# A change to a kernel

A Trainium2 kernel in raw Bass. Each change is traced through the code before it is run; then its result is given, and at the end why.

## The inputs

From the reference program:

~~~python
kernel_name = 'mk_adj_preln_d2_adj_r2_6acee7'
_drawn_inputs = setup_inputs
def setup_inputs(seed: int=0):
    np.random.seed(seed)
    _w = jnp.asarray
    def _rec_inputs():
        import jax
        import jax.numpy as jnp
        _gk = jax.random.key(seed)
        x = -0.006082 + 1.001 * jax.random.normal(jax.random.fold_in(_gk, 1), (8192, 64), jnp.float32)
        _a = jax.random.bernoulli(jax.random.fold_in(_gk, 2), 0.00195312, (8192, 8192))
        adj = _a.astype(jnp.int32)
        return (x, adj)
    x, adj = _rec_inputs()
    def _L0_gnn_setup():
        import jax, jax.numpy as jnp
        import numpy as np
        ALPHA = 0.2
        NEG_INF = -9000000000000000.0
        key = jax.random.key(seed)
        k1, k2, k3, k4 = jax.random.split(key, 4)
        N, F_IN, F_OUT = (512, 64, 64)
        h = jax.random.normal(k1, (N, F_IN), dtype=jnp.float32)
        adj = jax.random.randint(k2, (N, N), 0, 2, dtype=jnp.int32)
        lim_W = 1.414 * np.sqrt(6.0 / (F_IN + F_OUT))
        W = jax.random.uniform(k3, (F_IN, F_OUT), minval=-lim_W, maxval=lim_W, dtype=jnp.float32)
        lim_a = 1.414 * np.sqrt(6.0 / (2 * F_OUT + 1))
        a = jax.random.uniform(k4, (2 * F_OUT, 1), minval=-lim_a, maxval=lim_a, dtype=jnp.float32)
        return {'h': h, 'adj': adj, 'W': W, 'a': a}
    _L0_gnn_all = _L0_gnn_setup()
    _L0_gnn_in = {k: v for k, v in _L0_gnn_all.items() if k in ('W', 'a')}
    del _L0_gnn_all
    def _L1_gnn_setup():
        import jax, jax.numpy as jnp
        import numpy as np
        N = 8192
        D = 64
        key = jax.random.key(seed)
        k1, k2, k3 = jax.random.split(key, 3)
        x = jax.random.normal(k1, (N, D), dtype=jnp.float32)
        adj_mat = jax.random.randint(k2, (N, N), 0, 2, dtype=jnp.int32)
        U = jax.random.normal(k3, (D, D), dtype=jnp.float32)
        return {'x': x, 'adj_mat': adj_mat, 'U': U}
    _L1_gnn_all = _L1_gnn_setup()
    _L1_gnn_in = {k: v for k, v in _L1_gnn_all.items() if k in ('U',)}
    del _L1_gnn_all
    return {'x': x, 'adj': adj, 'L0_gnn_W': _L0_gnn_in['W'], 'L0_gnn_a': _L0_gnn_in['a'], 'L1_gnn_U': _L1_gnn_in['U']}
def setup_inputs(seed=0):
    import zlib
    import numpy as np
    out = dict(_drawn_inputs(seed))
    spreads = {}
    factors = {}
    for name, (base, spread) in spreads.items():
        noise = np.random.default_rng([zlib.crc32(name.encode()), seed]).standard_normal(out[name].shape)
        drawn = base * np.exp(spread * noise) if base else spread * noise
        out[name] = jnp.asarray(drawn.astype(out[name].dtype))
    for name, factor in factors.items():
        out[name] = (out[name] * factor).astype(out[name].dtype)
    return out
~~~

## The kernel

This version passes the check below. Parts that the changes do not touch are left out, as marked.

~~~python
from contextlib import ExitStack
import concourse.bass as bass
from concourse import mybir
P = 128
N = 8192
D = 64
NB = N // P
B = 4
NS = NB // B
UNIT = 2048
UB = N // UNIT
UT = UNIT // P
NU = NB * UB
US = B * UB
SLOTS = 12
BODY = SLOTS * UB
LAG = US + 8
NL = NU + LAG
DX = D + 1
VW = 2 * DX
QR = 3
GT = 2
HW = D + 1 + D
GW = GT * HW
STAGE = 4
EPS = 1e-5
SLOPE = 0.2
LOW = 2.0 ** 11
VMAX = 2.0 ** 14
HSCALE = 2.0 ** 11
# ... lines 31 to 36 left out
ALU = mybir.AluOpType
ACT = mybir.ActivationFunctionType
AX = mybir.AxisListType
def build(nc, x, adj, W, a, U, x1_dram, t_dram, out):
    with ExitStack() as ctx:
        signals = {}
        def sb(name, shape, dt):
            return ctx.enter_context(nc.sbuf_tensor(name, shape, dt))
        def sem(name):
            if name not in signals:
                signals[name] = ctx.enter_context(nc.semaphore(name))
            return signals[name]
        ring = sb("adj_ring", [P, SLOTS * N], F8)
        tb = sb("t_rows", [P, N], F32)
        V = sb("V", [P, NB, 2 * VW], F16)
        acc = sb("sums", [P, NB, DX], F32)
        Q = sb("coded", [P, QR, UNIT], BF16)
        M = sb("masks", [P, 2, 2, UNIT], BF16)
# ... lines 55 to 62 left out
        ns = sb("neg_s", [P, NB], F32)
        alpha = sb("alpha", [P, NB], F32)
        beta = sb("beta", [P, NB], F32)
        ident = sb("ident", [P, P], BF16)
        identf = sb("identf", [P, P], F32)
        UTx = sb("UT_blocks", [P, P], F32)
        meanW = sb("mean_Wh", [P, D], F32)
        cst = sb("consts", [P, 16], F32)
        m56, neg_T, neg_T2, g_inv, t_max = (cst[:, i:i + 1] for i in range(5))
        def over(start, parts, *shape):
            size = 4
            for n in shape:
                size *= n
            flat = ring[0:parts, start:start + size].bitcast(F32)
            if len(shape) == 2:
                flat = flat.rearrange("p (a b) -> p a b", a=shape[0])
            if len(shape) == 3:
                flat = flat.rearrange("p (a b c) -> p a b c", a=shape[0], b=shape[1])
            return flat
        xs = over(4 * N, P, NB, D)
        sq = over(6 * N, P, NB, D)
        hT = over(6 * N, P, NB // 2, P)
        Wh = over(8 * N, P, NB, D + 2)
        vt = [over(4 * N, P, 2, UT, DX), over(6 * N, P, 2, UT, DX)]
        at = 8 * N + 4 * NB * (D + 2)
        e1, e2, z, v0, v1, v2, v3, hsum = (over(at + 256 * i, P, NB) for i in range(8))
        at += 8 * 256
        Wx = over(at, P, 2 * (D + 2))
        WT2, UU = over(at + 576, D, P), over(at + 1088, D, P)
        a12, Wsq, tT = over(at + 1600, D, 2), over(at + 1664, D, D), over(at + 1920, D, P)
        ones, hs2 = over(at + 2432, P, P), over(at + 2944, P, P)
        tm, stT = over(at + 3456, P, 1), over(at + 3460, 1, 1)
        x1s = over(4 * N, P, NB, D)
        outs = over(6 * N, P, NB, D)
# ... lines 97 to 99 left out
        psT = ctx.enter_context(nc.psum_tensor("psT", [P, 4, 512], F32))
        psA = ctx.enter_context(nc.psum_tensor("psA", [P, 2, 512], F32))
        psL = ctx.enter_context(nc.psum_tensor("psL", [P, 2, 512], F32))
# ... lines 103 to 107 left out
        added = sem("added")
        landed = [sem(f"adj_landed{i}") for i in range(SLOTS)]
        def after(eng, signal, count):
            if not isinstance(count, int) or count > 0:
                eng.wait_ge(signal, count)
        def place(lap, r):
            lap, r = lap + r // BODY, r % BODY
            return lap, r, lap * BODY + r, lap * SLOTS + r // UB, lap * (BODY // US) + r // US
        def columns(v, lo, hi, width):
            return v[:, lo:hi].unsqueeze(2).broadcast_to([P, hi - lo, width])
        def groups(k, n):
            return [(g, slice(n // k * g, n // k * (g + 1))) for g in range(k)]
        block = ctx.enter_context(nc.Block())
        @block.sync
        def _(sp):
            xg = x.rearrange("(g b p) d -> g p b d", p=P, g=4)
            with nc.allow_non_contiguous_dma(reason="128 numbers"):
                sp.dma_start(a12, a.rearrange("(t f) o -> f (t o)", t=2)).then_inc(sem("w_landed"), 16)
            sp.wait_ge(sem("i_zeros"), 2)
            sp.dma_start(Wx[0:D, 0:D], W).then_inc(sem("w_landed"), 16)
            sp.dma_start(Wx[D:P, D + 2:2 * D + 2], W).then_inc(sem("w_landed"), 16)
            sp.dma_start(xs[:, 0:16, :], xg[0]).then_inc(sem("x_landed0"), 16)
            sp.dma_start(xs[:, 32:48, :], xg[2]).then_inc(sem("x_landed2"), 16)
            sp.dma_start(UU[:, 0:D], U).then_inc(sem("u_landed"), 16)
            sp.dma_start(UU[:, D:P], U).then_inc(sem("u_landed"), 16)
            sp.wait_ge(sem("i_tT"), 1)
            sp.dma_start(t_dram, tT).then_inc(sem("t_stored"), 16)
            sp.wait_ge(sem("t_stored"), 16)
            for c in range(UB):
# ... lines 137 to 157 left out
        def _(pool):
            def load(n):
                slot = n % SLOTS
                pool.dma_start(ring[:, slot * N:(slot + 1) * N], adj[n * P:(n + 1) * P, :],
                               max_dma_last_dim=8192).then_inc(landed[slot], 16)
            pool.memset(UTx[:], 0.0).then_inc(sem("i_zeros"), 1)
            load(0)
            pool.memset(ident[:], 0.0).then_inc(sem("i_zero"), 1)
            pool.memset(identf[:], 0.0).then_inc(sem("i_zero"), 1)
            pool.wait_ge(sem("i_zero"), 2)
            for m in (ident, identf):
                pool.affine_select(out=m[:], in_=m[:], compare_op=ALU.not_equal, fill=1.0, base=0,
                                   pattern=[[-1, P]], channel_multiplier=1).then_inc(sem("i_ident"), 1)
            for n in range(1, B):
                load(n)
            pool.memset(acc[:], 0.0).then_inc(added, 1)
            pool.memset(h2[:], HSCALE).then_inc(sem("i_h2"), 1)
            for g in (1, 3):
                bl = slice(16 * g, 16 * g + 16)
                pool.wait_ge(sem("i_mean"), g + 1)
                pool.tensor_tensor(xs[:, bl, :], xs[:, bl, :], columns(v1, bl.start, bl.stop, D),
                                   ALU.subtract).then_inc(sem("i_xc_pool"), 1)
            pool.wait_ge(sem("i_rstd"), 1)
            bl = slice(48, 64)
            pool.tensor_tensor(xs[:, bl, :], xs[:, bl, :], columns(v3, bl.start, bl.stop, D),
                               ALU.mult).then_inc(sem("i_h3"), 1)
            pool.wait_ge(sem("i_ev"), 2)
            for c in range(4):
                tiles = slice(UT * c, UT * c + UT)
                if c >= 2:
                    pool.wait_ge(sem("v_lo"), 2 * (c - 1))
                pool.tensor_tensor(vt[c % 2][:, 1, :, 0:D], Wh[:, tiles, 0:D],
                                   columns(v2, tiles.start, tiles.stop, D), ALU.mult).then_inc(sem("v_t2"), 1)
            pool.wait_ge(sem("i_done_dve"), 1)
            pool.wait_ge(sem("i_done_act"), 1)
            for n in range(B, SLOTS):
                load(n)
            def add(j):
                for g in (2 * j, 2 * j + 1):
                    ct = GT * (g % (NB // GT))
                    st = stage[:, g % STAGE]
                    pool.wait_ge(stage_ready, g + 1)
                    pool.wait_ge(added, 1 + 2 * max(0, g - NB // GT + 1))
                    pool.tensor_tensor(acc[:, ct:ct + GT, :], acc[:, ct:ct + GT, :], st[:, :, 0:DX],
                                       ALU.add).then_inc(added, 1)
# ... lines 203 to 206 left out
            def over_d(v):
                return v.unsqueeze(2).broadcast_to([P, B, D])
            def post(s, k):
                def need(name):
                    pool.wait_ge(sem(name), s + 1)
# ... lines 212 to 305 left out
        def _(dve):
            def need(name, count=1):
                dve.wait_ge(sem(name), count)
            def guess(y, v, half, done, count=0):
                i32 = mybir.dt.int32
                dve.tensor_scalar(y.bitcast(i32), v.bitcast(i32), 1, None,
                                  ALU.logical_shift_right).then_inc(sem(half), 1)
                need(half, count + 1)
                dve.tensor_scalar(y.bitcast(i32), y.bitcast(i32), -1.0, 1597463007.0, ALU.mult,
                                  ALU.add).then_inc(sem(done), 1)
            def rsqrt(y, v, tmp, name):
                guess(y, v, name + "_half", name)
                for i in range(3):
                    need(name, 3 * i + 1)
                    dve.scalar_tensor_tensor(out=tmp, in0=y, scalar=-0.5, in1=y, op0=ALU.mult,
                                             op1=ALU.mult).then_inc(sem(name), 1)
                    need(name, 3 * i + 2)
                    dve.tensor_tensor(tmp, tmp, v, ALU.mult).then_inc(sem(name), 1)
                    need(name, 3 * i + 3)
                    dve.scalar_tensor_tensor(out=y, in0=tmp, scalar=1.5, in1=y, op0=ALU.add,
                                             op1=ALU.mult).then_inc(sem(name), 1)
            dve.memset(Wx, 0.0).then_inc(sem("i_zeros"), 1)
            dve.memset(m56, -ONE8).then_inc(sem("i_m56"), 1)
            dve.memset(ones, 1.0).then_inc(sem("i_ones"), 1)
            for g, bl in groups(4, NB):
                need(f"x_landed{g}", 16)
                dve.tensor_reduce(v0[:, bl], xs[:, bl, :], AX.X, ALU.add).then_inc(sem("i_sum"), 1)
                need("i_sum", g + 1)
                dve.tensor_scalar(v1[:, bl], v0[:, bl], 1 / D, None, ALU.mult).then_inc(sem("i_mean"), 1)
                if g % 2 == 0:
                    need("i_mean", g + 1)
                    dve.tensor_tensor(xs[:, bl, :], xs[:, bl, :], columns(v1, bl.start, bl.stop, D),
                                      ALU.subtract).then_inc(sem("i_xc_dve"), 1)
            need("i_ps_WT")
            dve.tensor_copy(WT2[:, 0:D], psA[0:D, 0, 0:D]).then_inc(sem("i_WT"), 1)
            dve.tensor_copy(WT2[:, D:P], psA[0:D, 0, 0:D]).then_inc(sem("i_WT"), 1)
            dve.tensor_tensor(Wsq, Wx[0:D, 0:D], Wx[0:D, 0:D], ALU.mult).then_inc(sem("i_Wsq"), 1)
            for g, bl in groups(4, NB):
                need("i_sq", g + 1)
                dve.tensor_reduce(v2[:, bl], sq[:, bl, :], AX.X, ALU.add).then_inc(sem("i_sumsq"), 1)
            need("i_sumsq", 4)
            dve.tensor_scalar(v2, v2, 1 / D, EPS, ALU.mult, ALU.add).then_inc(sem("i_var"), 1)
            need("i_var")
            rsqrt(v3, v2, v0, "i_rstd_step")
            need("i_rstd_step", 10)
            dve.tensor_copy(v1, v3).then_inc(sem("i_rstd"), 1)
            for g, bl in groups(4, NB):
                if g < 3:
                    dve.tensor_tensor(xs[:, bl, :], xs[:, bl, :], columns(v3, bl.start, bl.stop, D),
                                      ALU.mult).then_inc(sem("i_h"), 1)
            need("i_ps_UT")
            dve.tensor_copy(UTx[0:D, 0:D], psL[0:D, 0, 0:D]).then_inc(sem("i_UT"), 1)
            dve.tensor_copy(UTx[D:P, D:P], psL[D:P, 0, 0:D]).then_inc(sem("i_UT"), 1)
            need("i_ps_Wa")
            dve.tensor_copy(Wx[0:D, D:D + 2], psA[0:D, 1, 0:2]).then_inc(sem("i_Wa"), 1)
            dve.tensor_copy(Wx[D:P, 2 * D + 2:2 * D + 4], psA[D:P, 1, 0:2]).then_inc(sem("i_Wa"), 1)
            i32 = mybir.dt.int32
            need("i_ps_norm")
            dve.tensor_reduce(t_max, psL[:, 1, 0:D], AX.X, ALU.max).then_inc(sem("i_g"), 1)
            need("i_g", 1)
            dve.tensor_scalar(t_max, t_max, 1e-30, None, ALU.max).then_inc(sem("i_g"), 1)
# ... lines 367 to 370 left out
                              ALU.add).then_inc(sem("i_g"), 1)
            need("i_g", 4)
            dve.tensor_scalar(g_inv, g_inv, 1 / 8.5, None, ALU.mult).then_inc(sem("i_g"), 1)
            for g in range(0, 16, 2):
                need("i_ps_Wh", g + 1)
                dve.tensor_copy(Wh[:, 4 * g:4 * g + 4, :].rearrange("p b n -> p (b n)"),
                                psA[:, 0, 0:4 * (D + 2)]).then_inc(sem("i_Wh_even"), 1)
            need("i_Wh_even", 8)
            need("i_Wh_odd", 8)
            dve.tensor_reduce(tm, Wh[:, :, D + 1], AX.X, ALU.max).then_inc(sem("i_tm"), 1)
            need("i_ps_tm")
            dve.tensor_reduce(stT, psL[0:1, 1, 0:P], AX.X, ALU.max).then_inc(sem("i_stT"), 1)
            need("i_ps_tT")
            dve.tensor_copy(tT, psL[0:D, 0, 0:P]).then_inc(sem("i_tT"), 1)
            dve.tensor_scalar(ns[:], Wh[:, :, D], -1.0, None, ALU.mult).then_inc(sem("i_neg_s"), 1)
            need("i_ps_T")
            dve.tensor_scalar(neg_T, psL[:, 1, 0:1], -1.0, None, ALU.mult).then_inc(sem("i_neg_T"), 1)
            dve.tensor_scalar(neg_T2, psL[:, 1, 0:1], -SLOPE, None, ALU.mult).then_inc(sem("i_neg_T"), 1)
            dve.tensor_copy(t_max, psL[:, 1, 0:1]).then_inc(sem("i_tmax"), 1)
            need("i_tmax")
            dve.tensor_scalar(z, Wh[:, :, D], t_max, 1.0 - SLOPE, ALU.add, ALU.mult).then_inc(sem("i_z"), 1)
            need("i_z")
            dve.tensor_scalar(alpha[:], z, 0.0, None, ALU.min).then_inc(sem("i_z_alpha"), 1)
            dve.tensor_scalar(beta[:], z, -1.0, 0.0, ALU.mult, ALU.min).then_inc(sem("i_z_beta"), 1)
            def coded(lap, r):
                lap, r, u, n, _ = place(lap, r)
                slot, c = r // UB, r % UB
                if c == 0:
                    dve.wait_ge(landed[slot], 16 * (lap + 1))
                if isinstance(u, int) and u < UB:
                    need(f"tb_landed{u}", 16)
                after(dve, t_ready, u - QR + 1)
                dve.scalar_tensor_tensor(
                    out=Q[:, r % QR, :], in0=tb[:, UNIT * c:UNIT * c + UNIT], scalar=ns[:, bass.ds(n, 1)],
                    in1=ring[:, slot * N + UNIT * c:slot * N + UNIT * (c + 1)].bitcast(U8),
                    op0=ALU.is_gt, op1=ALU.add).then_inc(q_ready, 1)
            def mask2(lap, r):
                lap, r, u, _, _ = place(lap, r)
                dve.wait_ge(m1_ready, u + 1)
                dve.tensor_scalar(M[:, r % 2, 1, :], pT[r % 2], ONE8, None,
                                  ALU.is_equal).then_inc(m2_ready, 1)
# ... lines 412 to 428 left out
                    guess(rstd, var, "d_half", "d_guess", s)
            need("i_e", 2)
            need("i_g", 5)
            dve.tensor_scalar(v1, e1, g_inv, VMAX * LOW, ALU.mult, ALU.mult).then_inc(sem("i_ev"), 1)
            dve.tensor_scalar(v2, e2, g_inv, VMAX * LOW, ALU.mult, ALU.mult).then_inc(sem("i_ev"), 1)
            need("i_ev", 2)
            need("i_neg_s")
            for c in range(4):
                tiles = slice(UT * c, UT * c + UT)
                buf = vt[c % 2]
                if c >= 2:
                    need("v_lo", 2 * (c - 1))
                for k, e in enumerate((e1, e2)):
                    dve.tensor_scalar(buf[:, k, :, D], e[:, tiles], VMAX * LOW, None, ALU.mult).then_inc(sem("v_te"), 1)
                dve.tensor_tensor(buf[:, 0, :, 0:D], Wh[:, tiles, 0:D], columns(v1, tiles.start, tiles.stop, D),
                                  ALU.mult).then_inc(sem("v_t1"), 1)
                if c == 1:
                    coded(0, 0)
                if c == 3:
                    coded(0, 1)
                for k in range(2):
                    need("v_hi", 2 * c + k + 1)
                    need(("v_t1", "v_t2")[k], c + 1)
                    need("v_te", 2 * c + 2)
                    dve.scalar_tensor_tensor(out=V[:, tiles, VW * k + DX:VW * k + VW],
                                             in0=V[:, tiles, VW * k:VW * k + DX], scalar=-LOW, in1=buf[:, k],
                                             op0=ALU.mult, op1=ALU.add).then_inc(sem("v_lo"), 1)
            def unit(lap, r, ahead=True, post_too=True):
                if ahead:
                    coded(lap, r + 2)
                mask2(lap, r)
                if post_too:
                    post(lap, r)
            need("i_hsum", 8)
            dve.tensor_reduce(v0[:, 0:1], hsum[:, 0:8], AX.X, ALU.add).then_inc(sem("i_htotal"), 1)
            need("i_htotal")
            dve.tensor_scalar(hs2, ones, v0[:, 0:1], None, ALU.mult).then_inc(sem("i_hs2"), 1)
            for r in range(BODY):
                unit(0, r, post_too=r >= US)
                if r == 1:
                    need("i_ps_mean")
                    dve.tensor_scalar(e1, psL[:, 0, 0:D], g_inv, 1 / N, ALU.mult, ALU.mult).then_inc(sem("i_mean_even"), 1)
                    dve.tensor_scalar(e2, psL[:, 0, D + 2:2 * D + 2], g_inv, 1 / N, ALU.mult,
                                      ALU.mult).then_inc(sem("i_mean_odd"), 1)
                    need("i_mean_even")
                    need("i_mean_odd")
                    dve.tensor_tensor(meanW[:], e1, e2, ALU.add).then_inc(sem("i_done_dve"), 1)
            with dve.Fori(1, NU // BODY) as lap:
                for r in range(BODY):
                    unit(lap, r)
# ... lines 479 to 509 left out
        def _(act):
            def need(name, count=1):
                act.wait_ge(sem(name), count)
            def wh_out(g):
                need("i_ps_Wh", g + 1)
                act.activation(Wh[:, 4 * g:4 * g + 4, :].rearrange("p b n -> p (b n)"),
                               psA[:, 1, 0:4 * (D + 2)], ACT.Copy).then_inc(sem("i_Wh_odd"), 1)
            xg = x.rearrange("(g b p) d -> g p b d", p=P, g=4)
            for g in (1, 3):
                act.dma_start(xs[:, 16 * g:16 * g + 16, :], xg[g]).then_inc(sem(f"x_landed{g}"), 16)
            for g, bl in groups(4, NB):
                need(("i_xc_dve", "i_xc_pool")[g % 2], g // 2 + 1)
                act.activation(sq[:, bl, :], xs[:, bl, :], ACT.Square).then_inc(sem("i_sq"), 1)
            for g in range(8):
                need("i_ps_hT", g + 1)
                if g == 0:
                    need("i_sumsq", 4)
                act.activation(hT[:, 4 * g:4 * g + 4, :].rearrange("p b n -> p (b n)"), psT[:, g % 4, :],
                               ACT.Relu, accum_out=hsum[:, g:g + 1]).then_inc(sem("i_hsum"), 1)
                if g:
                    wh_out(2 * g - 1)
            wh_out(15)
            need("i_neg_T", 2)
            act.activation(e1, Wh[:, :, D + 1], ACT.Exp, bias=neg_T).then_inc(sem("i_e"), 1)
            act.activation(e2, Wh[:, :, D + 1], ACT.Exp, bias=neg_T2, scale=SLOPE).then_inc(sem("i_e"), 1)
            for c in range(4):
                tiles = slice(UT * c, UT * c + UT)
                for k in range(2):
                    need(("v_t1", "v_t2")[k], c + 1)
                    need("v_te", 2 * c + 2)
                    act.activation(V[:, tiles, VW * k:VW * k + DX], vt[c % 2][:, k], ACT.Copy,
                                   scale=1 / LOW).then_inc(sem("v_hi"), 1)
            need("i_z_beta")
            act.activation(alpha[:], alpha[:], ACT.Exp).then_inc(sem("i_alpha"), 1)
            act.activation(beta[:], beta[:], ACT.Exp).then_inc(sem("i_done_act"), 1)
            need("i_m56")
            need("i_alpha")
            need("i_done_act")
            def mask1(lap, r):
                _, r, u, _, _ = place(lap, r)
                after(act, l1_done, u - 1)
                act.wait_ge(t_ready, u + 1)
                act.activation(M[:, r % 2, 0, :], pT[r % 2], ACT.Relu, bias=m56).then_inc(m1_ready, 1)
            def scaled(lap, r):
# ... lines 554 to 567 left out
            def post(lap, r):
                s, k = place(lap, r)[4] - 1, r % US
                if k == 2:
                    need("p_hp", s + 1)
                    act.activation(p2[:], p1[:], ACT.Relu, scale=-1.0).then_inc(sem("a_neg"), 1)
                    need("a_neg", s + 1)
                    act.activation(p3, p2[:], ACT.Exp, scale=-1.0).then_inc(sem("a_exp"), 1)
                if k == 5:
                    need("p_sq", s + 1)
                    act.activation(p1[:], p1[:], ACT.Relu, scale=HSCALE).then_inc(sem("a_relu"), 1)
            def unit(lap, r, first=False):
                mask1(lap, r)
                if r % UB == 0 and not (first and r == 0):
                    scaled(lap, r)
                if not first or r > LAG:
                    staged(lap, r)
                if not first or r >= US:
                    post(lap, r)
            for r in range(BODY):
                unit(0, r, first=True)
            with act.Fori(1, NU // BODY) as lap:
                for r in range(BODY):
                    unit(lap, r)
            for r in range(NU % BODY):
# ... lines 592 to 604 left out
        def _(pe):
            def need(name, count=1):
                pe.wait_ge(sem(name), count)
            need("i_ident", 2)
            need("w_landed", 48)
            pe.transpose(psA[0:D, 0, 0:D], Wx[0:D, 0:D], identf[0:D, 0:D]).then_inc(sem("i_ps_WT"), 1)
            need("i_WT", 2)
            pe.matmul(psA[:, 1, 0:2], WT2, a12, start=True, stop=True).then_inc(sem("i_ps_Wa"), 1)
# ... lines 613 to 615 left out
            need("u_landed", 32)
            pe.transpose(psL[:, 0, 0:D], UU, identf[0:D, 0:D]).then_inc(sem("i_ps_UT"), 1)
            def h_transposed(g):
                if g % 2 == 0:
                    need(*(("i_h", g // 2 + 1) if g < 6 else ("i_h3", 1)))
                after(pe, sem("i_hsum"), g - 3)
                for i in range(4):
                    last = pe.transpose(psT[:, g % 4, P * i:P * i + P],
                                        xs[:, 8 * g + 2 * i:8 * g + 2 * i + 2, :].rearrange("p b d -> p (b d)"),
                                        identf[:])
                last.then_inc(sem("i_ps_hT"), 1)
            h_transposed(0)
            for g in range(16):
                if g % 2 == 0:
                    if g < 14:
                        h_transposed(g // 2 + 1)
                    need("i_hsum", g // 2 + 1)
                if g == 0:
                    need("i_Wa", 2)
                if g >= 2:
                    need("i_Wh_odd" if g % 2 else "i_Wh_even", (g - 2) // 2 + 1)
                for i in range(2):
                    last = pe.matmul(psA[:, g % 2, i * 2 * (D + 2):(i + 1) * 2 * (D + 2)], hT[:, 2 * g + i, :], Wx,
                                     start=True, stop=True, skip_group_check=True)
                last.then_inc(sem("i_ps_Wh"), 1)
            need("i_tm")
            need("i_g", 1)
            pe.transpose(psL[0:1, 1, 0:P], tm, identf[:]).then_inc(sem("i_ps_tm"), 1)
            need("i_UT", 2)
            pe.transpose(psL[0:D, 0, 0:P], Wh[:, :, D + 1], identf[:]).then_inc(sem("i_ps_tT"), 1)
            need("i_stT")
            pe.matmul(psL[:, 1, 0:1], ones[0:1, :], stT, start=True, stop=True).then_inc(sem("i_ps_T"), 1)
            def transposes(lap, r):
                _, r, u, _, _ = place(lap, r)
                pe.wait_ge(q_ready, u + 1)
                after(pe, m2_ready, u - 1)
                for i in range(UT):
                    last = pe.transpose(pT[r % 2][:, P * i:P * i + P], Q[:, r % QR, P * i:P * i + P], ident[:])
                last.then_inc(t_ready, 1)
            def attend(lap, r, first):
                _, r, u, n, _ = place(lap, r)
                c = r % UB
                if c == 0:
                    after(pe, att_ready, 2 * (n - 1))
                if first and r < UB:
                    need("v_lo", 2 * (r + 1))
                pe.wait_ge(m2_ready, u + 1)
                for i in range(UT):
                    for k in range(2):
# ... lines 665 to 670 left out
            def sums_wait(lap, r):
                _, r, u, _, s = place(lap, r)
                if r % US == 0:
                    need("h2_ready", s + 1)
                    need("i_done_dve")
                last = NU - US if isinstance(u, int) else NU
                after(pe, stage_ready, min(2 * u, 2 * last) if isinstance(u, int) else 2 * u)
                if isinstance(u, int):
# ... lines 679 to 692 left out
            def unit(lap, r, first=False, ahead=True):
                if ahead:
                    transposes(lap, r + 1)
                two = not first or r >= LAG
                if two:
                    sums_wait(lap, r - LAG)
                attend(lap, r, first)
                if two:
                    sums(lap, r - LAG)
            transposes(0, 0)
            for r in range(BODY):
                unit(0, r, first=True)
                if r == 0:
                    need("i_hs2")
                    need("i_tT")
                    pe.matmul(psL[:, 0, 0:2 * (D + 2)], hs2, Wx, start=True, stop=True).then_inc(sem("i_ps_mean"), 1)
            with pe.Fori(1, NU // BODY) as lap:
                for r in range(BODY):
                    unit(lap, r)
# ... lines 712 to 737 left out
INPUTS = ["x", "adj", "L0_gnn_W", "L0_gnn_a", "L1_gnn_U"]
def kernel(**inputs):
# ... lines 740 to 744 left out
    for name in INPUTS:
        arrays[name] = np.ascontiguousarray(inputs[name])
        args.append(nc.dram_tensor(name, arrays[name].shape, mybir.dt.from_np(arrays[name].dtype),
                                   kind="ExternalInput").ap())
    x1_dram = nc.dram_tensor("x1_dram", (N, D), F32, kind="Internal").ap()
    t_dram = nc.dram_tensor("t_dram", (NB, P), F32, kind="Internal").ap()
    out = nc.dram_tensor("out", (N, D), F32, kind="ExternalOutput").ap()
# ... lines 752 to 754 left out
~~~

## The check

Each version is built for the chip and then run in the instruction-level simulator with its race detector on. The run must end, and the outputs must be finite and agree with the reference within bounds. A version can fail by a data race, a semaphore race, a deadlock, NaN or inf, wrong values, a read of memory that it has not written, or a refusal by the build. The simulator fills memory that was never written with NaN and refuses most reads of bytes that still belong to an earlier tile. The race detector takes semaphore waits and drains, with what follows from them, as order. Queue order serves between TensorE's matmuls and transposes, except in the row-tile case below; on another engine it does not order a compute instruction's write after an earlier compute instruction's read, whatever the distance. It also counts as data races, when nothing orders them, two engines on one PSUM bank and 32-partition quadrant, reads included; two matmuls from different row tiles of one tiling mode into one bank and quadrant; and two Pool instructions in which different Q7 cores both read or both write the same 16 partitions, the cores being counted from each operand's start partition. A wait on an engine's compute instruction covers its earlier compute instructions. Most reads of SBUF or PSUM bytes last written under another tensor's name are refused, padding included.

## Change 1, to the kernel above

~~~diff
--- before.py
+++ after.py
@@ -80,17 +80,17 @@
                 flat = flat.rearrange("p (a b c) -> p a b c", a=shape[0], b=shape[1])
             return flat
         xs = over(4 * N, P, NB, D)
-        sq = over(6 * N, P, NB, D)
         hT = over(6 * N, P, NB // 2, P)
+        sq = acc[:, :, 0:D]
         Wh = over(8 * N, P, NB, D + 2)
         vt = [over(4 * N, P, 2, UT, DX), over(6 * N, P, 2, UT, DX)]
         at = 8 * N + 4 * NB * (D + 2)
-        e1, e2, z, v0, v1, v2, v3, hsum = (over(at + 256 * i, P, NB) for i in range(8))
-        at += 8 * 256
+        e1, e2, z, total0, mean0, var0, rstd0, s0, t0, ev1, ev2, rs1, rs2 = (over(at + 256 * i, P, NB) for i in range(13))
+        at += 13 * 256
         Wx = over(at, P, 2 * (D + 2))
         WT2, UU = over(at + 576, D, P), over(at + 1088, D, P)
         a12, Wsq, tT = over(at + 1600, D, 2), over(at + 1664, D, D), over(at + 1920, D, P)
-        ones, hs2 = over(at + 2432, P, P), over(at + 2944, P, P)
+        ones, mean_col = over(at + 2432, P, P), over(at + 2944, D, P)
         tm, stT = over(at + 3456, P, 1), over(at + 3460, 1, 1)
         x1s = over(4 * N, P, NB, D)
         outs = over(6 * N, P, NB, D)
@@ -121,12 +121,12 @@
         @block.sync
         def _(sp):
             xg = x.rearrange("(g b p) d -> g p b d", p=P, g=4)
-            with nc.allow_non_contiguous_dma(reason="128 numbers"):
-                sp.dma_start(a12, a.rearrange("(t f) o -> f (t o)", t=2)).then_inc(sem("w_landed"), 16)
+            sp.dma_start(xs[:, 0:16, :], xg[0]).then_inc(sem("x_landed0"), 16)
             sp.wait_ge(sem("i_zeros"), 2)
             sp.dma_start(Wx[0:D, 0:D], W).then_inc(sem("w_landed"), 16)
             sp.dma_start(Wx[D:P, D + 2:2 * D + 2], W).then_inc(sem("w_landed"), 16)
-            sp.dma_start(xs[:, 0:16, :], xg[0]).then_inc(sem("x_landed0"), 16)
+            with nc.allow_non_contiguous_dma(reason="128 numbers"):
+                sp.dma_start(a12, a.rearrange("(t f) o -> f (t o)", t=2)).then_inc(sem("w_landed"), 16)
             sp.dma_start(xs[:, 32:48, :], xg[2]).then_inc(sem("x_landed2"), 16)
             sp.dma_start(UU[:, 0:D], U).then_inc(sem("u_landed"), 16)
             sp.dma_start(UU[:, D:P], U).then_inc(sem("u_landed"), 16)
@@ -161,37 +161,45 @@
                 pool.dma_start(ring[:, slot * N:(slot + 1) * N], adj[n * P:(n + 1) * P, :],
                                max_dma_last_dim=8192).then_inc(landed[slot], 16)
             pool.memset(UTx[:], 0.0).then_inc(sem("i_zeros"), 1)
-            load(0)
             pool.memset(ident[:], 0.0).then_inc(sem("i_zero"), 1)
             pool.memset(identf[:], 0.0).then_inc(sem("i_zero"), 1)
             pool.wait_ge(sem("i_zero"), 2)
-            for m in (ident, identf):
+            for m in (identf, ident):
                 pool.affine_select(out=m[:], in_=m[:], compare_op=ALU.not_equal, fill=1.0, base=0,
                                    pattern=[[-1, P]], channel_multiplier=1).then_inc(sem("i_ident"), 1)
-            for n in range(1, B):
+            for n in range(B):
                 load(n)
-            pool.memset(acc[:], 0.0).then_inc(added, 1)
             pool.memset(h2[:], HSCALE).then_inc(sem("i_h2"), 1)
             for g in (1, 3):
                 bl = slice(16 * g, 16 * g + 16)
                 pool.wait_ge(sem("i_mean"), g + 1)
-                pool.tensor_tensor(xs[:, bl, :], xs[:, bl, :], columns(v1, bl.start, bl.stop, D),
+                pool.tensor_tensor(xs[:, bl, :], xs[:, bl, :], columns(mean0, bl.start, bl.stop, D),
                                    ALU.subtract).then_inc(sem("i_xc_pool"), 1)
-            pool.wait_ge(sem("i_rstd"), 1)
-            bl = slice(48, 64)
-            pool.tensor_tensor(xs[:, bl, :], xs[:, bl, :], columns(v3, bl.start, bl.stop, D),
-                               ALU.mult).then_inc(sem("i_h3"), 1)
-            pool.wait_ge(sem("i_ev"), 2)
-            for c in range(4):
+            def v_product(c):
                 tiles = slice(UT * c, UT * c + UT)
                 if c >= 2:
-                    pool.wait_ge(sem("v_lo"), 2 * (c - 1))
+                    pool.wait_ge(sem("v_lo2"), c - 1)
                 pool.tensor_tensor(vt[c % 2][:, 1, :, 0:D], Wh[:, tiles, 0:D],
-                                   columns(v2, tiles.start, tiles.stop, D), ALU.mult).then_inc(sem("v_t2"), 1)
-            pool.wait_ge(sem("i_done_dve"), 1)
-            pool.wait_ge(sem("i_done_act"), 1)
+                                   columns(ev2, tiles.start, tiles.stop, D), ALU.mult).then_inc(sem("v_t2"), 1)
+            def v_rest(c):
+                tiles = slice(UT * c, UT * c + UT)
+                pool.wait_ge(sem("v_t2"), c + 1)
+                pool.wait_ge(sem("v_te2"), c + 1)
+                pool.wait_ge(sem("v_hi2"), c + 1)
+                pool.tensor_tensor(vt[c % 2][:, 1], vt[c % 2][:, 1], V[:, tiles, VW:VW + DX],
+                                   ALU.subtract).then_inc(sem("v_rest2"), 1)
+            pool.wait_ge(sem("i_ev"), 1)
+            v_product(0)
+            for c in range(4):
+                if c + 1 < 4:
+                    v_product(c + 1)
+                v_rest(c)
+            pool.wait_ge(sem("i_mean_Wh"), 1)
+            pool.wait_ge(sem("v_lo1"), 4)
+            pool.wait_ge(sem("v_lo2"), 4)
             for n in range(B, SLOTS):
                 load(n)
+            pool.memset(acc[:], 0.0).then_inc(added, 1)
             def add(j):
                 for g in (2 * j, 2 * j + 1):
                     ct = GT * (g % (NB // GT))
@@ -329,36 +337,43 @@
             dve.memset(ones, 1.0).then_inc(sem("i_ones"), 1)
             for g, bl in groups(4, NB):
                 need(f"x_landed{g}", 16)
-                dve.tensor_reduce(v0[:, bl], xs[:, bl, :], AX.X, ALU.add).then_inc(sem("i_sum"), 1)
+                dve.tensor_reduce(total0[:, bl], xs[:, bl, :], AX.X, ALU.add).then_inc(sem("i_sum"), 1)
                 need("i_sum", g + 1)
-                dve.tensor_scalar(v1[:, bl], v0[:, bl], 1 / D, None, ALU.mult).then_inc(sem("i_mean"), 1)
+                dve.tensor_scalar(mean0[:, bl], total0[:, bl], 1 / D, None, ALU.mult).then_inc(sem("i_mean"), 1)
                 if g % 2 == 0:
                     need("i_mean", g + 1)
-                    dve.tensor_tensor(xs[:, bl, :], xs[:, bl, :], columns(v1, bl.start, bl.stop, D),
+                    dve.tensor_tensor(xs[:, bl, :], xs[:, bl, :], columns(mean0, bl.start, bl.stop, D),
                                       ALU.subtract).then_inc(sem("i_xc_dve"), 1)
-            need("i_ps_WT")
-            dve.tensor_copy(WT2[:, 0:D], psA[0:D, 0, 0:D]).then_inc(sem("i_WT"), 1)
-            dve.tensor_copy(WT2[:, D:P], psA[0:D, 0, 0:D]).then_inc(sem("i_WT"), 1)
-            dve.tensor_tensor(Wsq, Wx[0:D, 0:D], Wx[0:D, 0:D], ALU.mult).then_inc(sem("i_Wsq"), 1)
+                if g == 0:
+                    need("i_ps_WT")
+                    dve.tensor_copy(WT2[:, 0:D], psA[0:D, 0, 0:D]).then_inc(sem("i_WT"), 1)
+                    dve.tensor_copy(WT2[:, D:P], psA[0:D, 0, 0:D]).then_inc(sem("i_WT"), 1)
+                    dve.tensor_tensor(Wsq, Wx[0:D, 0:D], Wx[0:D, 0:D], ALU.mult).then_inc(sem("i_Wsq"), 1)
+                if g == 1:
+                    need("i_ps_Wa")
+                    dve.tensor_copy(Wx[0:D, D:D + 2], psA[0:D, 1, 0:2]).then_inc(sem("i_Wa"), 1)
+                    dve.tensor_copy(Wx[D:P, 2 * D + 2:2 * D + 4], psA[D:P, 1, 0:2]).then_inc(sem("i_Wa"), 1)
+            def Wh_out(g):
+                need("i_ps_Wh", g + 1)
+                dve.tensor_copy(Wh[:, 4 * g:4 * g + 4, :].rearrange("p b n -> p (b n)"),
+                                psA[:, 0, 0:4 * (D + 2)]).then_inc(sem("i_Wh_even"), 1)
             for g, bl in groups(4, NB):
+                Wh_out(2 * g)
                 need("i_sq", g + 1)
-                dve.tensor_reduce(v2[:, bl], sq[:, bl, :], AX.X, ALU.add).then_inc(sem("i_sumsq"), 1)
-            need("i_sumsq", 4)
-            dve.tensor_scalar(v2, v2, 1 / D, EPS, ALU.mult, ALU.add).then_inc(sem("i_var"), 1)
-            need("i_var")
-            rsqrt(v3, v2, v0, "i_rstd_step")
-            need("i_rstd_step", 10)
-            dve.tensor_copy(v1, v3).then_inc(sem("i_rstd"), 1)
-            for g, bl in groups(4, NB):
-                if g < 3:
-                    dve.tensor_tensor(xs[:, bl, :], xs[:, bl, :], columns(v3, bl.start, bl.stop, D),
-                                      ALU.mult).then_inc(sem("i_h"), 1)
+                dve.tensor_reduce(var0[:, bl], sq[:, bl, :], AX.X, ALU.add).then_inc(sem("i_sumsq"), 1)
+            Wh_out(8)
             need("i_ps_UT")
             dve.tensor_copy(UTx[0:D, 0:D], psL[0:D, 0, 0:D]).then_inc(sem("i_UT"), 1)
             dve.tensor_copy(UTx[D:P, D:P], psL[D:P, 0, 0:D]).then_inc(sem("i_UT"), 1)
-            need("i_ps_Wa")
-            dve.tensor_copy(Wx[0:D, D:D + 2], psA[0:D, 1, 0:2]).then_inc(sem("i_Wa"), 1)
-            dve.tensor_copy(Wx[D:P, 2 * D + 2:2 * D + 4], psA[D:P, 1, 0:2]).then_inc(sem("i_Wa"), 1)
+            need("i_sumsq", 4)
+            dve.tensor_scalar(var0, var0, 1 / D, EPS, ALU.mult, ALU.add).then_inc(sem("i_var"), 1)
+            need("i_var")
+            rsqrt(rstd0, var0, total0, "i_rstd")
+            Wh_out(10)
+            need("i_rstd", 10)
+            dve.tensor_scalar(rs1, rstd0, VMAX * LOW, None, ALU.mult).then_inc(sem("i_rs"), 1)
+            dve.tensor_scalar(rs2, rstd0, VMAX, None, ALU.mult).then_inc(sem("i_rs"), 1)
+            Wh_out(12)
             i32 = mybir.dt.int32
             need("i_ps_norm")
             dve.tensor_reduce(t_max, psL[:, 1, 0:D], AX.X, ALU.max).then_inc(sem("i_g"), 1)
@@ -371,24 +386,25 @@
                               ALU.add).then_inc(sem("i_g"), 1)
             need("i_g", 4)
             dve.tensor_scalar(g_inv, g_inv, 1 / 8.5, None, ALU.mult).then_inc(sem("i_g"), 1)
-            for g in range(0, 16, 2):
-                need("i_ps_Wh", g + 1)
-                dve.tensor_copy(Wh[:, 4 * g:4 * g + 4, :].rearrange("p b n -> p (b n)"),
-                                psA[:, 0, 0:4 * (D + 2)]).then_inc(sem("i_Wh_even"), 1)
+            Wh_out(14)
             need("i_Wh_even", 8)
             need("i_Wh_odd", 8)
-            dve.tensor_reduce(tm, Wh[:, :, D + 1], AX.X, ALU.max).then_inc(sem("i_tm"), 1)
+            dve.tensor_tensor(t0, Wh[:, :, D + 1], rstd0, ALU.mult).then_inc(sem("i_t"), 1)
+            need("i_t")
+            dve.tensor_reduce(tm, t0, AX.X, ALU.max).then_inc(sem("i_tm"), 1)
+            dve.tensor_tensor(s0, Wh[:, :, D], rstd0, ALU.mult).then_inc(sem("i_s"), 1)
+            need("i_ps_tT")
+            dve.tensor_copy(tT, psL[0:D, 0, 0:P]).then_inc(sem("i_tT"), 1)
             need("i_ps_tm")
             dve.tensor_reduce(stT, psL[0:1, 1, 0:P], AX.X, ALU.max).then_inc(sem("i_stT"), 1)
-            need("i_ps_tT")
-            dve.tensor_copy(tT, psL[0:D, 0, 0:P]).then_inc(sem("i_tT"), 1)
-            dve.tensor_scalar(ns[:], Wh[:, :, D], -1.0, None, ALU.mult).then_inc(sem("i_neg_s"), 1)
+            need("i_s")
+            dve.tensor_scalar(ns[:], s0, -1.0, None, ALU.mult).then_inc(sem("i_neg_s"), 1)
             need("i_ps_T")
             dve.tensor_scalar(neg_T, psL[:, 1, 0:1], -1.0, None, ALU.mult).then_inc(sem("i_neg_T"), 1)
             dve.tensor_scalar(neg_T2, psL[:, 1, 0:1], -SLOPE, None, ALU.mult).then_inc(sem("i_neg_T"), 1)
             dve.tensor_copy(t_max, psL[:, 1, 0:1]).then_inc(sem("i_tmax"), 1)
             need("i_tmax")
-            dve.tensor_scalar(z, Wh[:, :, D], t_max, 1.0 - SLOPE, ALU.add, ALU.mult).then_inc(sem("i_z"), 1)
+            dve.tensor_scalar(z, s0, t_max, 1.0 - SLOPE, ALU.add, ALU.mult).then_inc(sem("i_z"), 1)
             need("i_z")
             dve.tensor_scalar(alpha[:], z, 0.0, None, ALU.min).then_inc(sem("i_z_alpha"), 1)
             dve.tensor_scalar(beta[:], z, -1.0, 0.0, ALU.mult, ALU.min).then_inc(sem("i_z_beta"), 1)
@@ -429,50 +445,53 @@
                     guess(rstd, var, "d_half", "d_guess", s)
             need("i_e", 2)
             need("i_g", 5)
-            dve.tensor_scalar(v1, e1, g_inv, VMAX * LOW, ALU.mult, ALU.mult).then_inc(sem("i_ev"), 1)
-            dve.tensor_scalar(v2, e2, g_inv, VMAX * LOW, ALU.mult, ALU.mult).then_inc(sem("i_ev"), 1)
+            need("i_rs", 2)
+            dve.scalar_tensor_tensor(out=ev2, in0=e2, scalar=g_inv, in1=rs2, op0=ALU.mult,
+                                     op1=ALU.mult).then_inc(sem("i_ev"), 1)
+            dve.scalar_tensor_tensor(out=ev1, in0=e1, scalar=g_inv, in1=rs1, op0=ALU.mult,
+                                     op1=ALU.mult).then_inc(sem("i_ev"), 1)
             need("i_ev", 2)
             need("i_neg_s")
-            for c in range(4):
+            def v_part(c):
+                tiles, buf = slice(UT * c, UT * c + UT), vt[c % 2]
+                if c >= 2:
+                    need("v_lo1", c - 1)
+                    need("v_lo2", c - 1)
+                dve.tensor_scalar(buf[:, 1, :, D], e2[:, tiles], VMAX, None, ALU.mult).then_inc(sem("v_te2"), 1)
+                dve.tensor_scalar(buf[:, 0, :, D], e1[:, tiles], VMAX * LOW, None, ALU.mult).then_inc(sem("v_t1"), 1)
+                dve.tensor_tensor(buf[:, 0, :, 0:D], Wh[:, tiles, 0:D], columns(ev1, tiles.start, tiles.stop, D),
+                                  ALU.mult).then_inc(sem("v_t1"), 1)
+            def v_low(c):
                 tiles = slice(UT * c, UT * c + UT)
-                buf = vt[c % 2]
-                if c >= 2:
-                    need("v_lo", 2 * (c - 1))
-                for k, e in enumerate((e1, e2)):
-                    dve.tensor_scalar(buf[:, k, :, D], e[:, tiles], VMAX * LOW, None, ALU.mult).then_inc(sem("v_te"), 1)
-                dve.tensor_tensor(buf[:, 0, :, 0:D], Wh[:, tiles, 0:D], columns(v1, tiles.start, tiles.stop, D),
-                                  ALU.mult).then_inc(sem("v_t1"), 1)
-                if c == 1:
-                    coded(0, 0)
-                if c == 3:
-                    coded(0, 1)
-                for k in range(2):
-                    need("v_hi", 2 * c + k + 1)
-                    need(("v_t1", "v_t2")[k], c + 1)
-                    need("v_te", 2 * c + 2)
-                    dve.scalar_tensor_tensor(out=V[:, tiles, VW * k + DX:VW * k + VW],
-                                             in0=V[:, tiles, VW * k:VW * k + DX], scalar=-LOW, in1=buf[:, k],
-                                             op0=ALU.mult, op1=ALU.add).then_inc(sem("v_lo"), 1)
+                need("v_hi1", c + 1)
+                need("v_t1", 2 * c + 2)
+                dve.scalar_tensor_tensor(out=V[:, tiles, DX:VW], in0=V[:, tiles, 0:DX], scalar=-LOW,
+                                         in1=vt[c % 2][:, 0], op0=ALU.mult, op1=ALU.add).then_inc(sem("v_lo1"), 1)
             def unit(lap, r, ahead=True, post_too=True):
                 if ahead:
                     coded(lap, r + 2)
                 mask2(lap, r)
                 if post_too:
                     post(lap, r)
-            need("i_hsum", 8)
-            dve.tensor_reduce(v0[:, 0:1], hsum[:, 0:8], AX.X, ALU.add).then_inc(sem("i_htotal"), 1)
-            need("i_htotal")
-            dve.tensor_scalar(hs2, ones, v0[:, 0:1], None, ALU.mult).then_inc(sem("i_hs2"), 1)
+            v_part(0)
+            v_part(1)
+            v_low(0)
+            coded(0, 0)
+            v_low(1)
+            coded(0, 1)
             for r in range(BODY):
                 unit(0, r, post_too=r >= US)
-                if r == 1:
+                if r < 2:
+                    v_part(r + 2)
+                    v_low(r + 2)
+                if r == 2:
+                    need("i_ps_col")
+                    dve.tensor_scalar(mean_col, ones[0:D, :], psL[0:D, 0, 0:1], 1 / N, ALU.mult,
+                                      ALU.mult).then_inc(sem("i_mean_col"), 1)
+                if r == 3:
                     need("i_ps_mean")
-                    dve.tensor_scalar(e1, psL[:, 0, 0:D], g_inv, 1 / N, ALU.mult, ALU.mult).then_inc(sem("i_mean_even"), 1)
-                    dve.tensor_scalar(e2, psL[:, 0, D + 2:2 * D + 2], g_inv, 1 / N, ALU.mult,
-                                      ALU.mult).then_inc(sem("i_mean_odd"), 1)
-                    need("i_mean_even")
-                    need("i_mean_odd")
-                    dve.tensor_tensor(meanW[:], e1, e2, ALU.add).then_inc(sem("i_done_dve"), 1)
+                    dve.tensor_scalar(meanW[:], psL[:, 0, 0:D], g_inv, 1.0, ALU.mult,
+                                      ALU.mult).then_inc(sem("i_mean_Wh"), 1)
             with dve.Fori(1, NU // BODY) as lap:
                 for r in range(BODY):
                     unit(lap, r)
@@ -517,34 +536,38 @@
             xg = x.rearrange("(g b p) d -> g p b d", p=P, g=4)
             for g in (1, 3):
                 act.dma_start(xs[:, 16 * g:16 * g + 16, :], xg[g]).then_inc(sem(f"x_landed{g}"), 16)
-            for g, bl in groups(4, NB):
-                need(("i_xc_dve", "i_xc_pool")[g % 2], g // 2 + 1)
-                act.activation(sq[:, bl, :], xs[:, bl, :], ACT.Square).then_inc(sem("i_sq"), 1)
             for g in range(8):
                 need("i_ps_hT", g + 1)
-                if g == 0:
-                    need("i_sumsq", 4)
                 act.activation(hT[:, 4 * g:4 * g + 4, :].rearrange("p b n -> p (b n)"), psT[:, g % 4, :],
-                               ACT.Relu, accum_out=hsum[:, g:g + 1]).then_inc(sem("i_hsum"), 1)
+                               ACT.Relu).then_inc(sem("i_hT"), 1)
                 if g:
                     wh_out(2 * g - 1)
+                if g % 2:
+                    bl = slice(8 * g - 8, 8 * g + 8)
+                    need(("i_xc_dve", "i_xc_pool")[g // 2 % 2], g // 4 + 1)
+                    act.activation(sq[:, bl, :], xs[:, bl, :], ACT.Square).then_inc(sem("i_sq"), 1)
             wh_out(15)
             need("i_neg_T", 2)
-            act.activation(e1, Wh[:, :, D + 1], ACT.Exp, bias=neg_T).then_inc(sem("i_e"), 1)
-            act.activation(e2, Wh[:, :, D + 1], ACT.Exp, bias=neg_T2, scale=SLOPE).then_inc(sem("i_e"), 1)
-            for c in range(4):
-                tiles = slice(UT * c, UT * c + UT)
-                for k in range(2):
-                    need(("v_t1", "v_t2")[k], c + 1)
-                    need("v_te", 2 * c + 2)
-                    act.activation(V[:, tiles, VW * k:VW * k + DX], vt[c % 2][:, k], ACT.Copy,
-                                   scale=1 / LOW).then_inc(sem("v_hi"), 1)
+            act.activation(e2, t0, ACT.Exp, bias=neg_T2, scale=SLOPE).then_inc(sem("i_e"), 1)
+            act.activation(e1, t0, ACT.Exp, bias=neg_T).then_inc(sem("i_e"), 1)
+            def v_parts(c):
+                tiles, buf = slice(UT * c, UT * c + UT), vt[c % 2]
+                need("v_t2", c + 1)
+                need("v_te2", c + 1)
+                act.activation(V[:, tiles, VW:VW + DX], buf[:, 1], ACT.Copy).then_inc(sem("v_hi2"), 1)
+                need("v_t1", 2 * c + 2)
+                act.activation(V[:, tiles, 0:DX], buf[:, 0], ACT.Copy, scale=1 / LOW).then_inc(sem("v_hi1"), 1)
+                need("v_rest2", c + 1)
+                act.activation(V[:, tiles, VW + DX:2 * VW], buf[:, 1], ACT.Copy, scale=LOW).then_inc(sem("v_lo2"), 1)
+            v_parts(0)
+            v_parts(1)
+            need("i_z_alpha")
+            act.activation(alpha[:], alpha[:], ACT.Exp).then_inc(sem("i_alpha"), 1)
             need("i_z_beta")
-            act.activation(alpha[:], alpha[:], ACT.Exp).then_inc(sem("i_alpha"), 1)
-            act.activation(beta[:], beta[:], ACT.Exp).then_inc(sem("i_done_act"), 1)
+            act.activation(beta[:], beta[:], ACT.Exp).then_inc(sem("i_beta"), 1)
             need("i_m56")
             need("i_alpha")
-            need("i_done_act")
+            need("i_beta")
             def mask1(lap, r):
                 _, r, u, _, _ = place(lap, r)
                 after(act, l1_done, u - 1)
@@ -585,6 +608,8 @@
                     post(lap, r)
             for r in range(BODY):
                 unit(0, r, first=True)
+                if r < 2:
+                    v_parts(r + 2)
             with act.Fori(1, NU // BODY) as lap:
                 for r in range(BODY):
                     unit(lap, r)
@@ -617,8 +642,8 @@
             pe.transpose(psL[:, 0, 0:D], UU, identf[0:D, 0:D]).then_inc(sem("i_ps_UT"), 1)
             def h_transposed(g):
                 if g % 2 == 0:
-                    need(*(("i_h", g // 2 + 1) if g < 6 else ("i_h3", 1)))
-                after(pe, sem("i_hsum"), g - 3)
+                    need(("i_xc_dve", "i_xc_pool")[g // 2 % 2], g // 4 + 1)
+                after(pe, sem("i_hT"), g - 3)
                 for i in range(4):
                     last = pe.transpose(psT[:, g % 4, P * i:P * i + P],
                                         xs[:, 8 * g + 2 * i:8 * g + 2 * i + 2, :].rearrange("p b d -> p (b d)"),
@@ -629,7 +654,7 @@
                 if g % 2 == 0:
                     if g < 14:
                         h_transposed(g // 2 + 1)
-                    need("i_hsum", g // 2 + 1)
+                    need("i_hT", g // 2 + 1)
                 if g == 0:
                     need("i_Wa", 2)
                 if g >= 2:
@@ -638,13 +663,18 @@
                     last = pe.matmul(psA[:, g % 2, i * 2 * (D + 2):(i + 1) * 2 * (D + 2)], hT[:, 2 * g + i, :], Wx,
                                      start=True, stop=True, skip_group_check=True)
                 last.then_inc(sem("i_ps_Wh"), 1)
+            need("i_t")
+            need("i_UT", 2)
+            pe.transpose(psL[0:D, 0, 0:P], t0, identf[:]).then_inc(sem("i_ps_tT"), 1)
             need("i_tm")
             need("i_g", 1)
             pe.transpose(psL[0:1, 1, 0:P], tm, identf[:]).then_inc(sem("i_ps_tm"), 1)
-            need("i_UT", 2)
-            pe.transpose(psL[0:D, 0, 0:P], Wh[:, :, D + 1], identf[:]).then_inc(sem("i_ps_tT"), 1)
             need("i_stT")
             pe.matmul(psL[:, 1, 0:1], ones[0:1, :], stT, start=True, stop=True).then_inc(sem("i_ps_T"), 1)
+            need("i_tT")
+            for b in range(NB):
+                last = pe.matmul(psL[0:D, 0, 0:1], Wh[:, b, 0:D], rstd0[:, b:b + 1], start=(b == 0), stop=(b == NB - 1))
+            last.then_inc(sem("i_ps_col"), 1)
             def transposes(lap, r):
                 _, r, u, _, _ = place(lap, r)
                 pe.wait_ge(q_ready, u + 1)
@@ -658,7 +688,8 @@
                 if c == 0:
                     after(pe, att_ready, 2 * (n - 1))
                 if first and r < UB:
-                    need("v_lo", 2 * (r + 1))
+                    need("v_lo1", r + 1)
+                    need("v_lo2", r + 1)
                 pe.wait_ge(m2_ready, u + 1)
                 for i in range(UT):
                     for k in range(2):
@@ -672,7 +703,7 @@
                 _, r, u, _, s = place(lap, r)
                 if r % US == 0:
                     need("h2_ready", s + 1)
-                    need("i_done_dve")
+                    need("i_mean_Wh")
                 last = NU - US if isinstance(u, int) else NU
                 after(pe, stage_ready, min(2 * u, 2 * last) if isinstance(u, int) else 2 * u)
                 if isinstance(u, int):
@@ -702,10 +733,10 @@
             transposes(0, 0)
             for r in range(BODY):
                 unit(0, r, first=True)
-                if r == 0:
-                    need("i_hs2")
-                    need("i_tT")
-                    pe.matmul(psL[:, 0, 0:2 * (D + 2)], hs2, Wx, start=True, stop=True).then_inc(sem("i_ps_mean"), 1)
+                if r == 2:
+                    need("i_mean_col")
+                    pe.matmul(psL[:, 0, 0:D], mean_col, identf[0:D, 0:D], start=True,
+                              stop=True).then_inc(sem("i_ps_mean"), 1)
             with pe.Fori(1, NU // BODY) as lap:
                 for r in range(BODY):
                     unit(lap, r)
~~~

### Trace

1. The diff in order.
- Overlay: `sq` moves from ring offset 6N to `acc[:, :, 0:D]`. Thirteen 256-byte columns replace eight, and `hs2` becomes `mean_col`.
- SP: the `a12` load moves after the W loads.
- Pool: load(0) moves, `identf` is filled first, the normalising product goes, the V work is split into `v_product`/`v_rest`, and `acc` is zeroed after the loads.
- DVE: new column names. The WT and Wa copies move into the mean loop, `Wh_out(g)` is interleaved with the `sq` reductions, and rstd is applied after Wh. `v_part`/`v_low` are split and the mean is formed from `i_ps_col`.
- ACT: `Square` moves into the hT loop, after `wh_out`. `v_parts` is added.
- PE: transposes wait on `i_xc_*` and `i_hT`, t0 is transposed first, and 64 column matmuls go into psL bank 0. The mean matmul moves to r == 2.

2. Do the overlays fit? `at` starts at 8N + 4·64·66 = 8N + 16896, the columns add 3328, and the last item ends 3464 bytes further on, at 8N + 23688. Three slots from 8N hold 24576, so everything stays inside slots 8 to 10. `hT` takes 32·128·4 = 16384 bytes = 2N, and `mean_col` takes 512 bytes at at + 2944, ending at at + 3456 where `tm` begins. No overlap is introduced.

3. Is `sq` in `acc` safe against the later zeroing? ACT writes it, DVE reads it into `var0`, and Pool's `memset(acc)` follows `pool.wait_ge(sem("i_mean_Wh"), 1)`. That increment is a DVE instruction long after the reductions, and a wait covers earlier ones on the engine. The name is the same tensor, so no foreign-name read arises.

4. Start of the kernel. SP waits `i_zeros` 2 (Pool's UTx memset and DVE's Wx memset), then brings `w_landed` to 48. PE waits `i_ident` 2 and `w_landed` 48, then raises `i_ps_WT`. DVE in the mean loop at g = 0 waits for it, copies twice (`i_WT` 2), and PE then raises `i_ps_Wa`. DVE at g = 1 takes that. Pool's two subtracts wait `i_mean` 2 and 4, both raised by DVE without needing Pool. Lines 613-615 of PE are left out; `dve` has raised `i_Wsq` by then in any case. The mean loop ends.

5. The transposes. `need(("i_xc_dve", "i_xc_pool")[g // 2 % 2], g // 4 + 1)` gives g = 0: dve 1, g = 2: pool 1, g = 4: dve 2, g = 6: pool 2. These match the 16-block groups that `8 * g` falls in. psT bank reuse is held by `after(pe, sem("i_hT"), g - 3)`.

6. The Wh pipeline couples three engines, so the first question is whether their queue orders are compatible. PE at index g waits `i_Wh_even` or `i_Wh_odd` for (g - 2)//2 + 1 before its matmul:
- index 2: even 1; index 4: even 2; index 6: even 3; index 8: even 4.
- index 3: odd 1; index 5: odd 2; index 7: odd 3; index 9: odd 4.

`i_Wh_even` is raised only by DVE's `Wh_out`, `i_Wh_odd` only by ACT's `wh_out`.

7. ACT's order is:
- g = 0: hT0.
- g = 1: hT1, wh_out(1), Square (`i_sq` 1).
- g = 2: hT2, wh_out(3).
- g = 3: hT3, wh_out(5), Square (`i_sq` 2).
- g = 4: hT4, wh_out(7).
- g = 5: hT5, wh_out(9), Square (`i_sq` 3).

DVE's order is Wh_out(0), wait `i_sq` 1, reduce; Wh_out(2), wait `i_sq` 2, reduce; Wh_out(4), wait `i_sq` 3, reduce; Wh_out(6), wait `i_sq` 4; then Wh_out(8).

8. Run by hand. PE indices 0 and 1 need `i_hT` 1 and `i_Wa` 2, so `i_ps_Wh` = 2. DVE does Wh_out(0) (even 1) and ACT wh_out(1) (odd 1), then `i_sq` 1. Indices 2 and 3 run, DVE does Wh_out(2) (even 2), ACT wh_out(3) (odd 2). Indices 4 and 5 need even 2 and odd 2, both met, so `i_ps_Wh` = 6. ACT does wh_out(5) (odd 3) and raises `i_sq` 2. DVE passes, reduces, and does Wh_out(4), which needs `i_ps_Wh` 5; even becomes 3. DVE then stops at `need("i_sq", 3)`.

9. Next trip. PE index 6 needs even 3, met; index 7 needs odd 3, met; `i_ps_Wh` = 8. ACT's wh_out(7) passes (odd 4). PE index 8 issues `h_transposed(5)` after `i_xc_dve` 2 and `i_hT` 2, then passes `i_hT` 5. It then waits `i_Wh_even` for (8 - 2)//2 + 1 = 4, while the value is 3. ACT writes hT5 and reaches wh_out(9), `need("i_ps_Wh", 10)`, while the value is 8.

10. Can any of the three move?
- The fourth even increment is Wh_out(6), in DVE's program after the wait for `i_sq` 3.
- `i_sq` 3 is ACT's Square at g = 5, placed after wh_out(9).
- wh_out(9) needs PE index 9, which is behind index 8.
- PE index 8 needs the fourth even increment.

The cycle DVE → ACT → PE → DVE is closed. Each engine has its own in-order instruction stream and meets the others only through semaphores, as the Trainium skill's architecture page describes, so a blocked wait holds what follows. No timing changes it. The old code had all Squares before the hT loop, so `i_sq` never depended on Wh there.

11. Could an earlier race come first? psA bank 0 passes from the WT copy (`i_WT` 2) to the Wh matmuls; bank 1 passes after `i_Wa` 2. Reuse of each bank waits on its reader's count. psL bank 0 is read by the UT copy only after Wh_out(8), which is not reached. Square and the PE transposes both only read `xs`, after the subtract. DVE and Pool update disjoint block ranges of `xs`. Nothing unordered is seen before the stop.

12. Remaining places, briefly. The 64 column matmuls wait `i_tT` before bank 0 is rewritten, and `i_mean_col` and `i_ps_mean` alternate properly; `v_rest` waits `v_hi2` before overwriting the buffer. None of these lines is reached.

13. Ranking: the cycle of steps 8 to 10 is certain on every schedule and is met in the setup, before any adjacency work. The forecast is a deadlock, with DVE at `i_sq` 3, ACT at `i_ps_Wh` 10 and PE at `i_Wh_even` 4.

Verdict before the run: it deadlocks (chance of passing: 2 in 100).

### Result

The version deadlocked.

~~~text
DeadlockException: Deadlock detected!
simulate(): machine quiescent with 45 timeline(s) still parked — deadlock:
  core 0 I-202: parked on SemWait { wait: SyncWait { sync_type: semaphore, id: 145, ant_name: Some("i_ev"), wait_mode: sem_ge_imm, wait_value: Some(1), wait_reg: None }, receive_overhead_ns: 35 }
  core 0 I-3830: parked on SemWait { wait: SyncWait { sync_type: semaphore, id: 192, ant_name: Some("i_sq"), wait_mode: sem_ge_imm, wait_value: Some(3), wait_reg: None }, receive_overhead_ns: 7 }
[cut]
~~~

## Trying a fix

Step 10 found it: `i_sq` 3 is the DVE wait in its cycle, and `i_ev` 1 is Pool behind DVE; the other parked lines are cut. The squares must precede the late `wh_out` calls. Swapping the two at g = 5 alone leaves `i_sq` 4 cyclic.

~~~diff
--- before.py
+++ after.py
@@ -543,7 +543,7 @@
                 if g:
                     wh_out(2 * g - 1)
-                if g % 2:
-                    bl = slice(8 * g - 8, 8 * g + 8)
-                    need(("i_xc_dve", "i_xc_pool")[g // 2 % 2], g // 4 + 1)
+                if g < 4:
+                    bl = slice(16 * g, 16 * g + 16)
+                    need(("i_xc_dve", "i_xc_pool")[g % 2], g // 2 + 1)
                     act.activation(sq[:, bl, :], xs[:, bl, :], ACT.Square).then_inc(sem("i_sq"), 1)
             wh_out(15)
~~~

`i_sq` 3 and 4 now follow `wh_out(3)` and `wh_out(5)`, whose PE indices need at most `i_Wh_even` 2, so DVE reaches `Wh_out(6)` and `Wh_out(8)`. The `i_xc` counts still match the four block groups and need nothing from the Wh pipeline. The printed V and mean handshakes trace through without a cycle. The remaining risk is a race or a stale semaphore name in left-out lines, hidden so far by the early stop. Chance of passing: 85 in 100.

The patched version passed the check.

The pass confirms that the cycle is gone in the simulator and that the check finds no second fault behind it; the patched version was not run on a chip. The patch cures the fault and gives up the spread of the squares over all eight hT steps. "The squares must precede the late `wh_out` calls" is too strong: DVE could instead issue `Wh_out(6)` before its wait for `i_sq` 3, and `Wh_out(8)` and `Wh_out(10)` before its wait for `i_sq` 4.

## Why change 1 failed

The rule comes from the code, with the Trainium skill's architecture page: each engine has its own instruction stream and synchronises through semaphores, so a wait may not depend on work queued behind it. Before the change, every `Square` stood ahead of the hT loop and depended on no Wh evacuation. A chip would hang too (not run): the debugging page names an unsatisfiable set of semaphore waits as a cause.

The trace in hindsight. Steps 6 to 10 decided it, and the message prints the DVE wait that they reached; the waits of ACT and PE follow from the code, as the other parked lines are cut. Step 13's "before any adjacency work" is false: Pool issues `load(0)` to `load(3)` before the cycle. Step 4's remark that `i_Wsq` has been raised holds on the printed DVE lines at g == 0; what the left-out PE lines wait for is not shown. Its "without needing Pool" is false: at g == 0 DVE waits for `i_ps_WT`, which PE raises after Pool's `i_ident` 2. Pool raises that ahead of the two subtracts, so no cycle comes of it. The result settles the stop; the patched version also bears out the overlay, the `acc` reuse and the column matmuls of steps 2, 3 and 12 in the simulator.

To carry over. When evacuations of a two-bank matmul pipeline are interleaved with a reduction fed by another engine, count for each wait how many of the waiting engine's own evacuations its producer needs, directly or through other engines, and check that at least that many precede the wait in the waiting engine's own order.
